# A change to a kernel

A Trainium2 kernel in raw Bass. Each change is traced through the code before it is run; then its result is given, and at the end why.

## The inputs

From the reference program:

~~~python
kernel_name = 'mk_gnn_ffn_d1_gnn_r8_321a0a'
~~~

The reference program's inputs, by name, type and shape:

~~~text
x: float32 [6250, 512]
src: int32 [106250]
dst: int32 [106250]
L0_gnn_W_self: float32 [512, 512]
L0_gnn_b_self: float32 [512]
L0_gnn_W_neigh: float32 [512, 512]
L0_gnn_gamma: float32 [512]
L0_gnn_beta: float32 [512]
L0_gnn_alpha: float32 []
L0_ffn_gate_weight: float32 [16, 512]
L0_ffn_w1: float32 [16, 256, 512]
L0_ffn_w2: float32 [16, 512, 256]
~~~

## The kernel

This version passes the check below. Parts that the changes do not touch are left out, as marked.

~~~python
import concourse.bass as bass
from concourse import mybir
from contextlib import ExitStack
P = 128
N, D, EXPERTS, FF = 6250, 512, 16, 256
EDGES = 106250
CHUNKS = D // P
TILES = -(-N // P)
TAIL = N - (TILES - 1) * P
HALF = 4
PARTS = -(-TILES // HALF)
UNROLL = 2 * HALF
ROUNDS = (TILES - 1) // UNROLL
GT = 4
GE_EDGES = GT * P
GROUPS = -(-EDGES // GE_EDGES)
GROUP_CHUNKS = -(-GROUPS // P)
STEPS = GROUPS + TILES
GRING = 4
BODY = 4
STEP_ROUNDS = STEPS // BODY
STEP_REST = STEPS - BODY * STEP_ROUNDS
HOTS = BODY
AHEAD = 4
BANKS = 2
# ... lines 26 to 39 stand in the diff
CREDIT = UNROLL
# ... lines 41 to 48 stand in the diff
def reuse(i, ring):
    return CREDIT - ring + i + 1
class Count:
    def __init__(self, eng, sem, start):
        self.eng, self.sem, self.start, self.n = eng, sem, start, 0
    def link(self, ins):
        ins.then_inc(self.sem, 1)
        self.n += 1
        self.eng.wait_ge(self.sem, self.start + self.n)
def part_tiles(q):
    return range(HALF * q, min(HALF * (q + 1), TILES))
def rows_of(i):
    return TAIL if i == TILES - 1 else P
def build(nc, x, src, dst, w_self, b_self, w_neigh, gamma, beta, alpha, gate_t, w1_t, w2_t, out):
    f32, f16, bf16, i32 = mybir.dt.float32, mybir.dt.float16, mybir.dt.bfloat16, mybir.dt.int32
    ALU = mybir.AluOpType
    ACT = mybir.ActivationFunctionType
    X = mybir.AxisListType.X
    ds = bass.ds
    ctx = ExitStack()
    with ctx:
        def sem(name):
            return ctx.enter_context(nc.semaphore(name))
        def sems(name, n):
            return [sem(f"{name}{i}") for i in range(n)]
        def sb(name, shape, dt=f32):
# ... lines 75 to 81 stand in the diff
        wparts = sb("wparts", [P, 2, 2, CHUNKS, D], f16)
        wsp, wnp = wparts[:, 0, :, :, :], wparts[:, 1, :, :, :]
        gwp = sb("gwp", [P, 2, CHUNKS, EXPERTS], f16)
        gammab = sb("gammab", [P, D])
        betab = sb("betab", [P, D])
        alphab = sb("alphab", [P, 1])
        alpha_less = sb("alpha_less", [P, 1])
        ident = sb("ident", [P, P])
        identh = sb("identh", [P, P], f16)
        identb = sb("identb", [P, P], bf16)
        ones = sb("ones", [P, P])
        before = sb("before", [P, EXPERTS + 1])
        before16 = sb("before16", [P, P], bf16)
        ones16 = sb("ones16", [P, P], bf16)
        onesh = sb("onesh", [P, 1], f16)
        kilo = sb("kilo", [P, P], f16)
        bparts = sb("bparts", [P, D], f16)
        shift = sb("shift", [EXPERTS, EXPERTS + 1])
# ... lines 100 to 106 stand in the diff
        first = sb("first", [P, TILES, EXPERTS], bf16)
        second = sb("second", [P, TILES, EXPERTS], bf16)
        top = sb("top", [P, 2, TILES])
        stats = sb("stats", [P, UNROLL, 6])
        mv = sb("mv", [P, 2 * UNROLL, 2])
# ... lines 112 to 120 left out
        WORK = 17920
        work = sb("work", [P, WORK])
        place = [0]
        def cut(words, start=None):
# ... lines 125 to 177 left out
        BT = BATCH[0][1]
        flatw = mixw[:, :, :, :].rearrange("p k t e -> p (k t e)")
        flats = stage[:, :, :].rearrange("p c n -> p (c n)")
        def wide_of(words):
            return words.rearrange("p (t e) -> p t e", e=EXPERTS)
        logit, cand, logit2 = (wide_of(flatw[:, n * BT * EXPERTS:(n + 1) * BT * EXPERTS]) for n in range(3))
        lead = flatw[:, 3 * BT * EXPERTS:3 * BT * EXPERTS + BT]
# ... lines 185 to 205 stand in the diff
        erow = gammab[:, 0:4 * SLOTS].rearrange("p (a k) -> p a k", a=4)
        w2 = cut(EXPERTS * 2 * D, 0).rearrange("p (e c n) -> p e c n", e=EXPERTS, c=2)
        mixt = cut(P).bitcast(bf16).rearrange("p (b n) -> p b n", b=2)
        yp = cut(D).bitcast(bf16).rearrange("p (a n) -> p a n", a=2)
# ... lines 210 to 212 left out
        after = old[:, STACKED:STACKED + 4 * 448].bitcast(f32)
# ... lines 214 to 216 left out
        zero = sb("zero", [P, D])
        y16 = mixw[0:EXPERTS, 1, :, :].rearrange("p t e -> p (t e)")[:, 0:D]
        ps = ctx.enter_context(nc.psum_tensor("ps", [P, 8, 512], f32))
        HBANK = 0
        def bank16(b, dt=f16):
            return ps[:, b, :].bitcast(dt)
        s_const, s_edge, s_pad = sem("s_const"), sem("s_edge"), sem("s_pad")
        s_wn, s_w = sem("s_wn"), sem("s_w")
        a_mv = sem("a_mv")
        a_x, a_st = sems("a_x", UNROLL), sems("a_st", HALF)
        a_stat, a_xs, a_t, a_hi, a_lo, a_mm, a_zhi, a_z = [sem(f"a_{n}") for n in ("stat", "xs", "t", "hi", "lo", "mm", "zhi", "z")]
        b_cmp, b_cnt, b_later, b_jb, b_hit, b_fin, b_idx, b_rel, b_row, b_done = [
            sem(f"b_{n}") for n in ("cmp", "cnt", "later", "jb", "hit", "fin", "idx", "rel", "row", "done")]
        w_max, w_tr, w_diag, w_bc, w_scale, w_hi, w_lo = [sem(f"w_{n}") for n in
                                                          ("max", "tr", "diag", "bc", "scale", "hi", "lo")]
        v_max, v_hi, v_lo = [sem(f"v_{n}") for n in ("max", "hi", "lo")]
        v_ld, v_ld2 = sem("v_ld"), sems("v_ld2", STAGES)
        c_g = sems("c_g", GRING)
# ... lines 235 to 245 stand in the diff
                                                               ("sum", "diag", "y", "ys", "rep", "yst")]
        g_ex, g_exd, g_soft, g_mixw, g_rt, g_rts, g_o, g_x, g_out = [sem(f"g_{n}") for n in
                                                                     ("ex", "exd", "soft", "mixw", "rt", "rts", "o", "x", "out")]
        f_back = sem("f_back")
        v_link, r_link, k_link, p_link, q_link = sem("v_link"), sem("r_link"), sem("k_link"), sem("p_link"), sem("q_link")
        def rounds(eng, body):
            with eng.Fori(0, ROUNDS) as it:
# ... lines 253 to 263 stand in the diff
            with eng.Fori(PARTS, LATE // BODY) as it:
                body(it, BODY, False)
            for it in range(LATE // BODY, STEP_ROUNDS):
                body(it, BODY, False, True)
# ... lines 268 to 270 left out
        block = ctx.enter_context(nc.Block())
        @block.sync
        def _(sp):
# ... lines 274 to 283 left out
            for a, t in ((src, srci), (dst, dsti)):
                for lo, hi in ((0, half), (half, whole)):
                    sp.dma_start(t[lo:hi, GROUP_CHUNKS - 1, :],
                                 a[early + lo * GE_EDGES:early + hi * GE_EDGES].rearrange("(p e) -> p e", e=GE_EDGES)).then_inc(s_edge, 16)
                sp.dma_start(t[whole:whole + 1, GROUP_CHUNKS - 1, 0:rest],
                             a[early + whole * GE_EDGES:EDGES].rearrange("(p e) -> p e", p=1)).then_inc(s_edge, 16)
            def load_x(i):
                r = rows_of(i)
                if i >= UNROLL:
                    sp.wait_ge(a_xs, i - UNROLL + 1)
                sp.dma_start(xin[0:r, i % UNROLL, :], x[i * P:i * P + r, :]).then_inc(a_x[i % UNROLL], 16)
# ... lines 295 to 305 left out
            def load_res(it, b, rows=P):
                sp.wait_ge(d_st[b % 2], 16 * (2 * it + b // 2 + 1))
                sp.nop(nofuse=True)
                sp.wait_ge(d_x2, HALF * it + b + 1)
                sp.dma_start(xl[0:rows, b % 2, :], x[ds((HALF * it + b) * P, rows), :]).then_inc(d_x[b % 2], 16)
            def load_w1(it, b):
                j = HALF * it + b
                sp.wait_ge(v_max, j + 1)
                sp.dma_start(stage[:, :, :].rearrange("p c n -> p (c n)"), w1_t[ds(j * P, P), :]).then_inc(v_ld, 16)
            def store_x1(it, b, rows=P):
                sp.wait_ge(d_x1, HALF * it + b + 1)
                sp.dma_start(x1_d[ds((HALF * it + b) * P, rows), :], xl[0:rows, b % 2, :]).then_inc(d_st[b % 2], 16)
            def load_raw(e):
                if e >= STAGES:
# ... lines 320 to 325 stand in the diff
                        sp.wait_ge(c_mm, TILES)
                        for e in range(STAGES):
                            load_raw(e)
                    if b + 1 < HALF:
                        load_res(it, b + 1)
                    else:
                        load_res(it + 1, 0, TAIL if then_tail else P)
# ... lines 333 to 338 stand in the diff
            load_res(0, 0)
            with sp.Fori(0, EXPERTS // HALF) as it:
                gnn(it, True)
            with sp.Fori(EXPERTS // HALF, LAST - 1) as it:
# ... lines 343 to 373 stand in the diff
            def store_out(it, n, rows):
                for b in range(n):
                    i = UNROLL * it + b
                    sp.wait_ge(g_x, ready(i))
                    sp.dma_start(out[ds(i * P, rows), :], slots[0:rows, ds(i, 1), :]).then_inc(g_out, 16)
# ... lines 379 to 381 left out
        def _(pool):
            ln = Count(pool, p_link, 0)
            loose = dict(allow_small_or_imprecise_dtypes=True)
# ... lines 385 to 391 left out
            ln.link(pool.affine_select(out=ident[:, :], in_=ones[:, :], compare_op=ALU.is_equal, fill=0.0, base=0,
                                       pattern=[[-1, P]], channel_multiplier=1))
            pool.iota(bounds[:, :], pattern=[[P, TILES - 1]], base=P, channel_multiplier=0, **loose)
            pool.iota(kvals[:, :], pattern=[[1, STEPS]], base=0, channel_multiplier=0, **loose).then_inc(s_const, 1)
            pool.memset(onesh[:, :], 1.0)
            pool.memset(kilo[:, :], SCALE)
            pool.memset(zero[:, :], 0.0)
            pool.memset(top[:, :, :], 0.0)
# ... lines 400 to 409 stand in the diff
                               pattern=[[1, P]], channel_multiplier=-1)
            pool.affine_select(out=shift[:, :], in_=ones[0:EXPERTS, 0:EXPERTS + 1], compare_op=ALU.is_equal, fill=0.0,
# ... lines 412 to 423 stand in the diff
                at, c = slice(q * HALF, q * HALF + n), slice(c0, c0 + n)
                v, g, f = (a[:, HALF:2 * HALF] for a in (var, guess, fix))
                pool.wait_ge(a_mv, q - 1)
                ln.link(pool.tensor_scalar(v, mv[:, c0:c0 + HALF, 1], EPS, None, ALU.add))
                ln.link(pool.tensor_scalar(g.bitcast(i32), v.bitcast(i32), -0.5, float(0x5f3759df), ALU.mult, ALU.add))
# ... lines 429 to 438 left out
                pool.tensor_scalar(gb[r, c], nmr[r, at], SCALE, None, ALU.mult).then_inc(a_stat, 1)
# ... lines 440 to 446 left out
            for g in range(GROUPS):
                if g >= GRING:
                    at = pool.value_load(finrow[0:1, g - GRING:g - GRING + 1], min_val=HOTS + 1, max_val=HOTS + STEPS)
                    pool.wait_ge(c_step, at)
                    pool.nop(nofuse=True)
                for w in range(GT):
                    t = GT * g + w
# ... lines 454 to 471 stand in the diff
                last = pool.tensor_tensor(mixw[:, k, :, :], pickd[:, :, :], wide(k), ALU.mult)
            lq = Count(pool, q_link, 0)
            lq.link(last)
            pool.tensor_tensor(mixw[:, 0, :, :], mixw[:, 0, :, :], mixw[:, 1, :, :], ALU.add).then_inc(g_mixw, 1)
        @block.scalar
        def _(act):
# ... lines 478 to 480 left out
            for to, what in ((ws[:, :, :], w_self.rearrange("(c p) n -> p c n", p=P)),
# ... lines 482 to 484 left out
                act.dma_start(to, what).then_inc(s_w, 16)
# ... lines 486 to 505 left out
            act.wait_ge(w_scale, 1)
# ... lines 507 to 509 left out
            for i in range(TILES):
# ... lines 511 to 517 left out
                if i == SELF_AT[2]:
                    act.wait_ge(w_scale, 2)
# ... lines 520 to 526 left out
            def distance(k, par):
                for w in range(GT):
                    last = act.activation(away[:, par, w, :], iota_row[:, :], ACT.Abs, bias=negd[:, ds(GT * k + w, 1)])
                last.then_inc(c_away, 1)
            def one_hots(k, slot):
                act.wait_ge(c_away, k + 1)
# ... lines 533 to 535 left out
            def take_self(i):
                rows = rows_of(i)
                act.wait_ge(c_mm, i + 1)
                act.activation(slots[0:rows, i, :], ps[0:rows, 5 + i % 2, :], ACT.Copy,
                               scale=wscale[0:rows, 5:6]).then_inc(c_self, 1)
            def take_turned(i):
                r = rows_of(i)
                act.wait_ge(d_t2, i + 1)
                if i >= 2:
                    act.wait_ge(d_lg, i - 1)
                act.copy(x2t[:, i % 2, :, :, 0:r], chunks16(bank16(4), r)).then_inc(d_xt, 1)
            def body(it, n, sides, late=False):
                for s in range(n):
                    k = BODY * it + s
# ... lines 550 to 556 stand in the diff
            distance(0, 0)
            distance(1, 1)
            one_hots(0, 0)
# ... lines 560 to 566 left out
            steps(act, body)
            act.wait_ge(w_scale, 3)
            def w1_high(e):
# ... lines 570 to 584 stand in the diff
                act.dma_start(slots[0:rows, ds(i, 1), :], x1_d[ds(i * P, rows), :].unsqueeze(1)).then_inc(f_back, 16)
            def hidden(it, loads):
                for b in range(RING):
                    k = RING * it + b
                    act.wait_ge(f_pre, RING + k + 1)
# ... lines 590 to 603 left out
            def mix(it, n, rows):
                for b in range(n):
# ... lines 606 to 608 left out
                    act.copy(mixt[:, b % 2, 0:rows], ps[:, 1 + b % 2, 0:rows]).then_inc(g_rts, 1)
            rounds(act, mix)
        @block.tensor
        def _(pe):
# ... lines 613 to 615 left out
            pe.sem_inc(f_mm, RING)
            pe.sem_inc(f_t, len(BY_PE))
# ... lines 618 to 620 left out
            def most(n, cols, bank, turns):
                pe.wait_ge(w_max, turns)
                pe.transpose(ps[0:n, bank, 0:P], cols, ident[:, :]).then_inc(w_tr, 1)
            def spread(n, bank, turns):
                pe.wait_ge(w_diag, turns)
                pe.matmul(ps[:, bank, 256:256 + 2 * n], ones[0:n, :], wpow[0:n, 4:4 + 2 * n], start=True, stop=True).then_inc(w_bc, 1)
# ... lines 627 to 644 left out
            def tiles_of_steps():
                pe.wait_ge(b_later, 1)
                pe.matmul(ps[:, 7, 0:STEPS], ones[0:NJ, :], later[0:NJ, :], start=True, stop=True).then_inc(b_jb, 1)
# ... lines 648 to 670 left out
            def project(i):
# ... lines 672 to 675 left out
                split_mm(ps[0:r, 2 + i % 2, :], lambda a, c: xt[:, i, a, c, 0:r], lambda w, c: wnp[:, w, c, :],
                         CHUNKS).then_inc(a_mm, 1)
# ... lines 678 to 687 left out
            def side(i):
                rows = rows_of(i)
                pe.wait_ge(c_self, i + 1)
                to = ps[0:rows, 5 + i % 2, :]
# ... lines 692 to 699 left out
            zero16 = zero[:, :].bitcast(f16)
# ... lines 701 to 703 left out
            def step(it, s):
                k = BODY * it + s
                both = pe.value_load(steprow[0:1, ds(k, 1)], min_val=TILE_FIELD * 2 * GRING + 1,
                                     max_val=TILE_FIELD * (GROUPS - 1 + 2 * GRING) + TILES)
                tile, group = both & (TILE_FIELD - 1), both >> 2
                bank, at = both & (BANKS - 1), (group & (16 * (GRING - 1))) * (GT * 2 * D // 16)
# ... lines 710 to 717 left out
                for w in range(GT):
                    last = pe.matmul(ps[:, BANKS:2 * BANKS, 0:1][:, ds(bank, 1), 0], hot[:, s, w, :], onesh[:, :], start=False, stop=True,
                                     skip_group_check=True)
# ... lines 721 to 723 left out
            def turn_x2(i):
                r = rows_of(i)
                pe.wait_ge(d_x2, 2 + i + 1)
# ... lines 727 to 730 left out
                last.then_inc(d_t2, 1)
            def gate(i):
                r, b = rows_of(i), i % 2
                pe.wait_ge(d_xt, i + 1)
                at = i % BT * EXPERTS
                split_mm(ps[0:r, 6 + i // BT, at:at + EXPERTS], lambda a, c: x2t[:, b, a, c, 0:r], lambda w, c: gwp[:, w, c, :],
                         CHUNKS).then_inc(d_lg, 1)
# ... lines 738 to 751 stand in the diff
                for s in range(n):
                    step(it, s)
                    k = BODY * it + s
                    if sides and k + AHEAD < TILES:
                        side(k + AHEAD)
                    if late and k > LATE:
                        turn_x2(k - LATE - 1)
                        if k > LATE + 1:
# ... lines 760 to 782 stand in the diff
                k = RING * it + b
                e = pe.value_load(expk[0:1, ds(k, 1)], min_val=0, max_val=EXPERTS - 1)
                if b in BY_PE:
                    pe.wait_ge(f_xt, len(BY_PE) * (it + 1) + BY_PE.index(b) + 1)
                else:
                    pe.wait_ge(f_x[b], 16 * (it + 1))
                pe.wait_ge(f_pre, k + 1)
                for c in range(CHUNKS):
                    both, high = w1[:, ds(e, 1), c, :, :], w1[:, ds(e, 1), c, 0, :]
                    pe.matmul(ps[:, HBANK + b, :].rearrange("p (u a n) -> p u a n", u=1, a=2), xft[:, b, 0, c, :], both,
                              start=c == 0, stop=c == CHUNKS - 1, skip_group_check=True)
                    last = pe.matmul(ps[:, HBANK + b, FF:2 * FF].unsqueeze(1), xft[:, b, 1, c, :], high,
                                     start=False, stop=c == CHUNKS - 1, skip_group_check=True)
# ... lines 796 to 805 stand in the diff
                    if b + 1 in BY_PE:
                        turn(it, b + 1)
                    hidden(it, b)
            pe.wait_ge(f_acc, RING + SLOTS)
            for c in range(FF // P):
# ... lines 811 to 844 left out
        def _(dve):
# ... lines 846 to 848 left out
            dve.sem_inc(d_x2, 2)
            dve.sem_inc(f_acc, RING)
            dve.sem_inc(f_pre, RING)
            dve.sem_inc(f_xt, len(BY_PE))
# ... lines 853 to 864 left out
            def powers(n, bank, to, turns):
# ... lines 866 to 874 left out
                dve.tensor_scalar(w[:, 4 + n:4 + 2 * n], ident[0:n, 0:n], w[:, 1:2], None, ALU.mult).then_inc(w_diag, 1)
                dve.wait_ge(w_bc, turns)
                dve.tensor_copy(wscale[:, to:to + n], ps[:, bank, 256:256 + n])
                dve.tensor_copy(wscale[:, 4 + to:4 + to + n], ps[:, bank, 256 + n:256 + 2 * n]).then_inc(w_scale, 1)
# ... lines 879 to 927 left out
            def scales_of(q):
                tiles = part_tiles(q)
# ... lines 930 to 942 left out
                at = slice(q * HALF, q * HALF + n)
# ... lines 944 to 1014 left out
            count = ln.n
            LINKS = 38
            def gnn(it, b, rows=P, maxima=False, tail=False):
                j, bank = HALF * it + b, (b + 1) % BANKS
                r = slice(0, rows)
                ln = Count(dve, k_link, j * LINKS)
                if tail:
                    dve.wait_ge(c_step, HOTS + STEPS)
# ... lines 1023 to 1025 left out
                slot, share, up1, shift1 = slots[r, ds(j, 1), :], inv[r, ds(j, 1)], rstd1[r, ds(j, 1)], nmr[r, ds(j, 1)]
# ... lines 1027 to 1034 left out
                dve.memset(ps[:, bank, :], 0.0).then_inc(c_ev, 1)
# ... lines 1036 to 1052 left out
                hi, lo = slots16[r, ds(j, 1), 0:D], slots16[r, ds(j, 1), D:2 * D]
                dve.tensor_scalar(x2f[r, :], x1, mean, unit, ALU.subtract, ALU.mult)
                ln.link(dve.tensor_scalar(hi, x1.unsqueeze(1), mean, unit, ALU.subtract, ALU.mult))
                dve.tensor_tensor(lo, x2f[r, :].unsqueeze(1), hi, ALU.subtract).then_inc(d_x2, 1)
# ... lines 1057 to 1067 left out
                    gnn(it, b)
            for b in range(HALF - 1):
                gnn(LAST - 1, b)
            def route(n):
# ... lines 1072 to 1077 stand in the diff
                col = t0 % BT * EXPERTS
                ln.link(dve.tensor_copy(logit[r, m, :], ps[r, 6 + t0 // BT, col:col + tiles * EXPERTS].rearrange("p (b e) -> p b e", b=tiles)))
                for k, (vals, pickd) in enumerate(((logit, first), (logit2, second))):
                    best = top[r, k, at]
                    ln.link(dve.tensor_reduce(best, vals[r, m, :], X, ALU.max))
# ... lines 1083 to 1089 left out
                masked = dve.tensor_tensor(mask[r, m, :], first[r, at, :], second[r, at, :], ALU.add)
                if tiles > 1:
# ... lines 1092 to 1095 left out
                    while span < tiles:
                        dve.tensor_copy(run[then][:, 0:span, :], run[now][:, 0:span, :])
                        masked = dve.tensor_tensor(run[then][:, span:tiles, :], run[now][:, span:tiles, :],
                                                   run[now][:, 0:tiles - span, :], ALU.add)
                        now, then, span = then, now, 2 * span
                        if span < tiles:
                            ln.link(masked)
# ... lines 1103 to 1175 stand in the diff
            dve.tensor_tensor(top[:, 1, :], top[:, 1, :], top[:, 0, :], ALU.mult).then_inc(g_soft, 1)
            count += ln.n
            def gather(it, b):
                k = RING * it + b
                e = dve.value_load(expk[0:1, ds(k, 1)], min_val=0, max_val=EXPERTS - 1)
                dve.wait_ge(f_acc, RING + k)
                dve.wait_ge(f_hid, k + 1)
                dve.tensor_tensor(sums[:, ds(e, 1), :], sums[:, ds(e, 1), :], hid[:, b:b + 1, :], ALU.add).then_inc(f_acc, 1)
            dve.wait_ge(e_done, 1)
            dve.wait_ge(f_zero, 1)
            def evict(it, b):
                n = BY_PE.index(b)
                dve.wait_ge(f_t, len(BY_PE) * (it + 1) + n + 1)
                dve.wait_ge(f_mm, RING * it + b + 1)
                dve.tensor_copy(xft[:, b, :, :, :], chunks16(bank16(6 + n), P)).then_inc(f_xt, 1)
            def halves(it, b):
                k = RING * it + b
                dve.wait_ge(f_mm, RING + k + 1)
                dve.wait_ge(f_acc, k + 1)
                dve.tensor_reduce(hid[:, b, :], ps[:, HBANK + b, :].rearrange("p (a n) -> p n a", a=2), X, ALU.add).then_inc(f_pre, 1)
# ... lines 1196 to 1205 left out
            dve.wait_ge(f_mm, RING + SLOTS)
# ... lines 1207 to 1225 left out
            dve.tensor_scalar(y16[0:EXPERTS, :], ps[0:EXPERTS, 0, :], es[0:EXPERTS, 5:6], None, ALU.mult).then_inc(g_ys, 1)
# ... lines 1227 to 1242 left out
            def mix(it, n, rows):
                for b in range(n):
# ... lines 1245 to 1247 left out
                    dve.tensor_tensor(slot, slot, ps[0:rows, 3 + b % 2, :].unsqueeze(1), ALU.add).then_inc(g_x, 1)
# ... lines 1249 to 1270 left out
~~~

## The check

Each version is built for the chip and then run in the instruction-level simulator with its race detector on. The run must end, and the outputs must be finite and agree with the reference within bounds. A version can fail by a data race, a semaphore race, a deadlock, NaN or inf, wrong values, a read of memory that it has not written, or a refusal by the build. The simulator fills memory that was never written with NaN and refuses most reads of bytes that still belong to an earlier tile.

## Change 1, to the kernel above

~~~diff
--- before.py
+++ after.py
@@ -26,14 +26,18 @@
 TILE_FIELD = 64
 ZBITS = 18
 LIST_AT = (2, 5, 10, 14)
-HELD = 8
+HELD = 14
+SUMS = 8
 LIST_TILES = 16
 SELF_AT = (17, 19, 21, 23, 25)
 SLOTS = -(-2 * N // P) + EXPERTS
 RING = 6
 BY_PE = (2, 5)
-CAP = (TILES + 1) * P
-DUMMY = EXPERTS * CAP
+MAPPED = 14
+MAPS = 2 * TILES // MAPPED
+BLOCK = 16
+BLOCKS = -(-TILES // BLOCK)
+NOWHERE = (P - 1) * P
 SCALE = 1024.0
 TOP = 2.0 ** 13
 EPS = 1e-5
@@ -41,8 +45,10 @@
 STAGES = 3
 BATCH = ((0, 32), (32, 16), (48, 1))
 LATE = STEPS - TILES
+POS_AT = ((5, 0), (0, 0), (0, 16 * EXPERTS))
 assert LATE % BODY == 0 and sum(n for _, n in BATCH) == TILES
 assert STEP_REST == 1 and TILES == HALF * (PARTS - 1) + 1 and BODY == HALF
+assert HELD - SUMS == RING and SLOTS <= P - 1
 assert TILES == UNROLL * ROUNDS + 1 and SLOTS % RING == 0 and BODY * PARTS <= STEPS
 def ready(i):
     return CREDIT + i + 1
@@ -75,7 +81,8 @@
             return ctx.enter_context(nc.sbuf_tensor(name, shape, dt))
         table = nc.dram_tensor("table", [N, 2 * D], f16).ap()
         x1_d = nc.dram_tensor("x1_d", [TILES * P, D], f32).ap()
-        bucket = nc.dram_tensor("bucket", [DUMMY + P + 16 * GRING, 2 * D], f16).ap()
+        x2_d = nc.dram_tensor("x2_d", [1 + N, 2 * D], f16).ap()
+        spare = nc.dram_tensor("spare", [16 * GRING, 2 * D], f16).ap()
         slots = sb("slots", [P, TILES, D])
         slots16 = slots[:, :, :].bitcast(f16)
         xt = slots16.rearrange("p t (a c n) -> p t a c n", a=2, c=CHUNKS)
@@ -100,7 +107,9 @@
         iota_row = sb("iota_row", [P, P])
         iota_p = sb("iota_p", [P, GROUP_CHUNKS])
         pick = sb("pick", [P, EXPERTS])
-        ecap = sb("ecap", [P, EXPERTS])
+        token = sb("token", [P, BLOCKS * BLOCK])
+        iota16 = sb("iota16", [P, P], f16)
+        kbase = sb("kbase", [EXPERTS, EXPERTS])
         rstd1 = sb("rstd1", [P, TILES])
         nmr = sb("nmr", [P, TILES])
         inv = sb("inv", [P, TILES])
@@ -185,21 +194,32 @@
         mask = wide_of(flatw[:, 0:BT * EXPERTS // 2].bitcast(bf16))
         run = [wide_of(flatw[:, a * BT * EXPERTS // 2:(a + 1) * BT * EXPERTS // 2].bitcast(bf16)) for a in (4, 5)]
         prod = cand
-        spot = wide_of(flats[:, 0:BT * EXPERTS])
-        rowf = flats[:, BT * EXPERTS:BT * EXPERTS + 2 * BT].rearrange("p (k t) -> p k t", k=2)
-        row = sb("row", [P, 2, TILES], i32)
-        total = sb("total", [P, EXPERTS], bf16)
+        spot = logit2
+        totals = sb("totals", [P, len(BATCH), EXPERTS], bf16)
+        after_w1 = [CHUNKS * EXPERTS * FF]
+        def cut_w(words):
+            after_w1[0] += words
+            return work[:, after_w1[0] - words:after_w1[0]]
+        rowf = cut_w(2 * TILES).rearrange("p (k t) -> p k t", k=2)
+        row, row_hi, row_lo = (cut_w(2 * TILES).bitcast(i32) for _ in range(3))
+        lof = cut_w(2 * TILES)
+        hi16 = cut_w(TILES).bitcast(f16)
+        met = cut_w(P)
+        idxf = cut_w(P)
+        spread_of = slots[:, 0:TILES // 2 + 1, :].rearrange("p t n -> p (t n)").bitcast(f16)
+        hots_hi, hots_lo = (spread_of[:, n * 2 * TILES * P:(n + 1) * 2 * TILES * P].rearrange("p (j n) -> p j n", j=2 * TILES)
+                            for n in range(2))
         w1 = cut(CHUNKS * EXPERTS * FF, 0).bitcast(f16).rearrange("p (e c a n) -> p e c a n", e=EXPERTS, c=CHUNKS, a=2)
         hid = cut(RING * FF, CHUNKS * EXPERTS * FF).rearrange("p (b n) -> p b n", b=RING)
         old = wparts[:, :, :, :, :].rearrange("p w a c n -> p (w a c n)")
         stage2 = old.bitcast(f32)[:, 0:STAGES * CHUNKS * FF].rearrange("p (b c n) -> p b c n", b=STAGES, c=CHUNKS)
         x2t = old[:, STAGES * 2 * CHUNKS * FF:STAGES * 2 * CHUNKS * FF + 4 * D].rearrange("p (b a c n) -> p b a c n", b=2, a=2, c=CHUNKS)
         xft = old[:, 0:RING * 2 * D].rearrange("p (b a c n) -> p b a c n", b=RING, a=2, c=CHUNKS)
-        xf = old[:, RING * 2 * D:(RING + len(BY_PE)) * 2 * D].rearrange("p (b n) -> p b n", b=len(BY_PE))
-        sums = slots[:, TILES - HELD:TILES, :].rearrange("p t (h f) -> p (t h) f", f=FF)
-        rowk = betab[0:1, 0:SLOTS].bitcast(i32)
+        xf = slots16[:, TILES - HELD:TILES - SUMS, :]
+        sums = slots[:, TILES - SUMS:TILES, :].rearrange("p t (h f) -> p (t h) f", f=FF)
+        idx2 = betab[:, 2 * SLOTS:3 * SLOTS].bitcast(i32)
+        kbaseb = betab[:, 3 * SLOTS:3 * SLOTS + EXPERTS]
         expk = betab[0:1, SLOTS:2 * SLOTS].bitcast(i32)
-        fillrow = sb("fillrow", [1, EXPERTS], i32)
         es = sb("es", [P, 8])
         steps49 = sb("steps49", [EXPERTS, TILES])
         reach = sb("reach", [EXPERTS + 1, SLOTS])
@@ -235,11 +255,10 @@
         c_step, c_away, c_hot, c_ev, c_mm, c_self = [sem(f"c_{n}") for n in ("step", "away", "hot", "ev", "mm", "self")]
         d_x, d_st = sems("d_res", 2), sems("d_st", 2)
         d_x1, d_x2, d_t2, d_xt = [sem(f"d_{n}") for n in ("x1", "x2", "t2", "xt")]
-        d_lg, d_mask, d_pos, d_row = [sem(f"d_{n}") for n in ("lg", "mask", "pos", "row")]
-        d_sc = [[sems(f"d_sc{par}{k}", HALF) for k in range(2)] for par in range(2)]
-        e_cnt, e_n, e_base, e_reach, e_list, e_done, e_fill = [sem(f"e_{n}") for n in
-                                                               ("cnt", "n", "base", "reach", "list", "done", "fill")]
-        f_x = sems("f_x", RING)
+        d_lg, d_mask, d_pos, d_x2st, d_zero = [sem(f"d_{n}") for n in ("lg", "mask", "pos", "x2st", "zero")]
+        i_row, i_lo, i_low, i_map, i_met, i_turn, i_idx = [sem(f"i_{n}") for n in ("row", "lo", "low", "map", "met", "turn", "idx")]
+        e_cnt, e_n, e_base, e_reach, e_list, e_done = [sem(f"e_{n}") for n in ("cnt", "n", "base", "reach", "list", "done")]
+        f_x, f_g = sems("f_x", RING), sems("f_g", RING)
         f_zero, f_t, f_xt, f_mm, f_pre, f_hid, f_acc = [sem(f"f_{n}") for n in ("zero", "t", "xt", "mm", "pre", "hid", "acc")]
         g_w2 = sems("g_w2", 4)
         g_sum, g_diag, g_y, g_ys, g_rep, g_yst = [sem(f"g_{n}") for n in
@@ -253,11 +272,6 @@
                 body(it, UNROLL, P)
             body(ROUNDS, 1, TAIL)
         LAST = PARTS - 1
-        def scattered(eng):
-            for par in range(2):
-                for k in range(2):
-                    for b in range(HALF):
-                        eng.wait_ge(d_sc[par][k][b], 16 * (1 + len(range(HALF * par + b, TILES, UNROLL))))
         def steps(eng, body):
             for it in range(PARTS):
                 body(it, BODY, True)
@@ -320,6 +334,11 @@
                     sp.wait_ge(v_lo, e - STAGES + 1)
                 sp.dma_start(stage2[:, e % STAGES, :, :].rearrange("p c n -> p (c n)"), w1_t[e * P:(e + 1) * P, :]
                              ).then_inc(v_ld2[e % STAGES], 16)
+            def store_x2(it, b, rows=P):
+                j = HALF * it + b
+                sp.wait_ge(d_x2, 2 + j + 1)
+                sp.nop(nofuse=True)
+                sp.dma_start(x2_d[ds(j * P + 1, rows), :].unsqueeze(1), slots16[0:rows, ds(j, 1), :]).then_inc(d_x2st, 16)
             def gnn(it, maxima, then_tail=False):
                 for b in range(HALF):
                     if then_tail and b == 1:
@@ -333,6 +352,7 @@
                     if maxima:
                         load_w1(it, b)
                     store_x1(it, b)
+                    store_x2(it, b)
             sp.wait_ge(w_lo, 2)
             for b in range(HALF):
                 sp.wait_ge(a_st[b], 16 * len(range(b, TILES, HALF)))
@@ -343,31 +363,20 @@
                 gnn(it, False)
             gnn(LAST - 1, False, then_tail=True)
             store_x1(LAST, 0, TAIL)
+            store_x2(LAST, 0, TAIL)
             for e in range(STAGES, EXPERTS):
                 load_raw(e)
-            sp.wait_ge(e_cnt, 1)
-            scattered(sp)
             sp.wait_ge(v_lo, EXPERTS)
-            sp.wait_ge(e_n, 1)
-            zeros = zero[:, :].bitcast(f16)
-            for e in range(0, EXPERTS, 2):
-                at = sp.value_load(fillrow[0:1, e:e + 1], min_val=e * CAP, max_val=e * CAP + N)
-                sp.dma_start(bucket[ds(at, P), :], zeros).then_inc(e_fill, 16)
-            sp.wait_ge(e_fill, 16 * EXPERTS)
-            sp.wait_ge(e_done, 1)
+            sp.wait_ge(d_lg, TILES)
             with sp.Fori(0, SLOTS // RING) as it:
                 for b in range(RING):
-                    k = RING * it + b
-                    at = sp.value_load(rowk[0:1, ds(k, 1)], min_val=0, max_val=DUMMY)
-                    if b in BY_PE:
-                        n = BY_PE.index(b)
-                        sp.wait_ge(f_t, len(BY_PE) * it + n + 1)
-                        sp.dma_start(xf[:, n, :], bucket[ds(at, P), :]).then_inc(f_x[b], 16)
-                    else:
+                    if b not in BY_PE:
+                        k = RING * it + b
+                        sp.wait_ge(f_g[b], 16 * (it + 1))
+                        sp.nop(nofuse=True)
                         sp.wait_ge(f_mm, k + 1)
                         sp.nop(nofuse=True)
-                        sp.dma_start_transpose(xft[:, b, :, :, :].rearrange("p a c n -> p (a c) n"), bucket[ds(at, P), :]
-                                               ).then_inc(f_x[b], 16)
+                        sp.dma_start_transpose(xft[:, b, :, :, :].rearrange("p a c n -> p (a c) n"), xf[:, b, :]).then_inc(f_x[b], 16)
             sp.wait_ge(f_mm, SLOTS + RING)
             for e in range(EXPERTS):
                 sp.dma_start(w2[:, e, :, :], w2_t[e, :, :].rearrange("(c p) n -> p c n", p=P)).then_inc(g_w2[e // 4], 16)
@@ -400,10 +409,12 @@
             pool.memset(first[:, :, :], 0.0)
             pool.memset(second[:, :, :], 0.0)
             pool.iota(pick[:, :], pattern=[[-1, EXPERTS]], base=EXPERTS, channel_multiplier=0, **loose)
-            pool.iota(ecap[:, :], pattern=[[CAP, EXPERTS]], base=0, channel_multiplier=0, **loose)
+            pool.iota(token[:, :].rearrange("p (b t) -> p b t", b=BLOCKS), pattern=[[0, BLOCKS], [P, BLOCK]], base=1,
+                      channel_multiplier=1, **loose)
             pool.iota(steps49[:, :], pattern=[[P, TILES]], base=0, channel_multiplier=0, **loose)
             pool.tensor_copy(identh[:, :], ident[:, :])
             pool.tensor_copy(identb[:, :], ident[:, :])
+            pool.tensor_copy(iota16[:, :], iota_row[:, :])
             pool.affine_select(out=before[:, :], in_=ones[:, 0:EXPERTS + 1], compare_op=ALU.is_gt, fill=0.0, base=0,
                                pattern=[[1, EXPERTS + 1]], channel_multiplier=-1)
             pool.affine_select(out=before16[:, :], in_=ones16[:, :], compare_op=ALU.is_gt, fill=0.0, base=0,
@@ -412,12 +423,9 @@
                                base=-1, pattern=[[1, EXPERTS + 1]], channel_multiplier=-1).then_inc(s_const, 1)
             pool.wait_ge(s_const, 2)
             for n, s in enumerate(c_g):
-                pool.dma_start(bucket[DUMMY + P + 16 * n:DUMMY + P + 16 * (n + 1), :],
+                pool.dma_start(spare[16 * n:16 * (n + 1), :],
                                zero[16 * n:16 * (n + 1), :].bitcast(f16)).then_inc(s, 16 * GT)
-            share = P // (4 * HALF)
-            for n, done in enumerate(d_sc[0][0] + d_sc[0][1] + d_sc[1][0] + d_sc[1][1]):
-                pool.dma_start(bucket[DUMMY + n * share:DUMMY + (n + 1) * share, :],
-                               zero[n * share:(n + 1) * share, :].bitcast(f16)).then_inc(done, 16)
+            pool.dma_start(x2_d[0:1, :], zero[0:1, :].bitcast(f16)).then_inc(d_zero, 16)
             def scales_of(q):
                 tiles = part_tiles(q)
                 n, r, c0 = len(tiles), slice(0, rows_of(tiles[-1])), q % 2 * HALF
@@ -454,18 +462,27 @@
                     pool.indirect_dma_start(
                         out=gath[:, g % GRING, w, :], out_offset=None, in_=table[:, :],
                         in_offset=bass.IndirectOffsetOnAxis(ap=idx_all[:, t:t + 1], axis=0)).then_inc(c_g[g % GRING], 16)
-            for n, (t0, count) in enumerate(BATCH):
-                pool.wait_ge(d_row, n + 1)
-                pool.nop(nofuse=True)
-                for i in range(t0, t0 + count):
-                    r = rows_of(i)
-                    for k in range(2):
-                        pool.indirect_dma_start(
-                            out=bucket[:, :], in_=slots16[0:r, i, :], in_offset=None,
-                            out_offset=bass.IndirectOffsetOnAxis(ap=row[0:r, k, i:i + 1], axis=0),
-                        ).then_inc(d_sc[i // HALF % 2][k][i % HALF], 16)
-            scattered(pool)
+            pool.wait_ge(d_zero, 16)
+            pool.wait_ge(d_t2, TILES)
+            pool.wait_ge(d_x2st, 16 * TILES)
             pool.memset(sums[:, :, :], 0.0).then_inc(f_zero, 1)
+            pool.wait_ge(i_row, 1)
+            for n in range(MAPS):
+                for j in range(n * MAPPED + MAPPED // 2, (n + 1) * MAPPED):
+                    t = j % TILES
+                    last = pool.tensor_scalar(hots_lo[:, j, :], iota_row[:, :], lof[:, j:j + 1], token[:, t:t + 1], ALU.is_equal, ALU.mult)
+                last.then_inc(i_low, 1)
+            pool.wait_ge(i_idx, 1)
+            for k in range(SLOTS):
+                it, b = divmod(k, RING)
+                if it:
+                    if b in BY_PE:
+                        pool.wait_ge(f_t, len(BY_PE) * it + BY_PE.index(b) + 1)
+                    else:
+                        pool.wait_ge(f_x[b], 16 * it)
+                pool.indirect_dma_start(
+                    out=xf[:, b, :], out_offset=None, in_=x2_d[:, :],
+                    in_offset=bass.IndirectOffsetOnAxis(ap=idx2[:, k:k + 1], axis=0)).then_inc(f_g[b], 16)
             pool.wait_ge(g_soft, 1)
             wide = lambda k: top[:, k, :].unsqueeze(2).to_broadcast([P, TILES, EXPERTS])
             for k, pickd in enumerate((first, second)):
@@ -550,7 +567,7 @@
                     act.wait_ge(c_hot, k + 2)
                     distance(k + 3, (s + 3) % 2)
                     one_hots(k + 2, (s + 2) % HOTS)
-                    if late:
+                    if late and k < STEPS - 1:
                         take_turned(k - LATE)
                     if sides and k + AHEAD < TILES:
                         take_self(k + AHEAD)
@@ -570,15 +587,12 @@
                 act.wait_ge(v_ld2[e % STAGES], 16 * (e // STAGES + 1))
                 act.activation(w1[:, e, :, 0, :], stage2[:, e % STAGES, :, :], ACT.Copy, scale=wscale[:, 3:4]).then_inc(v_hi, 1)
             for e in range(EXPERTS):
+                if e == STAGES:
+                    take_turned(TILES - 1)
                 w1_high(e)
             act.wait_ge(g_ex, 1)
             act.activation(top[:, 1, :], top[:, 1, :], ACT.Exp, scale=wscale[:, 6:7]).then_inc(g_exd, 1)
-            act.wait_ge(e_cnt, 1)
-            act.wait_ge(e_n, 1)
-            scattered(act)
-            for e in range(1, EXPERTS, 2):
-                at = act.value_load(fillrow[0:1, e:e + 1], min_val=e * CAP, max_val=e * CAP + N)
-                act.dma_start(bucket[ds(at, P), :], zero[:, :].bitcast(f16)).then_inc(e_fill, 16)
+            act.wait_ge(i_map, 1)
             for b in range(2):
                 act.wait_ge(d_st[b], 16 * (1 + len(range(b, TILES, 2))))
             def load_x1(i, rows):
@@ -738,14 +752,16 @@
             def place(n):
                 count, r = BATCH[n][1], rows_of(BATCH[n][0] + BATCH[n][1] - 1)
                 wide = count * EXPERTS
+                bank, at = POS_AT[n]
+                to = ps[0:r, bank, at:at + wide]
                 pe.wait_ge(d_mask, n + 1)
-                last = pe.matmul(ps[0:r, 5, 0:wide], before16[0:r, 0:r], mask[0:r, 0:count, :].rearrange("p b e -> p (b e)"),
+                last = pe.matmul(to, before16[0:r, 0:r], mask[0:r, 0:count, :].rearrange("p b e -> p (b e)"),
                                  start=True, stop=False)
                 if n:
-                    last = pe.matmul(ps[0:r, 5, 0:wide], ones16[:, 0:r], total[:, :].unsqueeze(1).to_broadcast([P, count, EXPERTS]),
+                    last = pe.matmul(to, ones16[:, 0:r], totals[:, n - 1, :].unsqueeze(1).to_broadcast([P, count, EXPERTS]),
                                      start=False, stop=count == 1)
                 if count > 1:
-                    last = pe.matmul(ps[0:r, 5, 0:wide], ones16[:, 0:r], run[1][:, 0:count, :].rearrange("p b e -> p (b e)"),
+                    last = pe.matmul(to, ones16[:, 0:r], run[1][:, 0:count, :].rearrange("p b e -> p (b e)"),
                                      start=False, stop=True)
                 last.then_inc(d_pos, 1)
             def body(it, n, sides, late=False):
@@ -760,23 +776,32 @@
                             gate(k - LATE - 2)
                     if late and k == STEPS - 2:
                         most(1, wmax[:, 2:3], 5, 3)
-                        place(0)
             steps(pe, body)
             spread(1, 5, 3)
             gate(TILES - 2)
+            pe.wait_ge(w_scale, 3)
+            place(0)
             turn_x2(TILES - 1)
             place(1)
             gate(TILES - 1)
             place(2)
-            pe.wait_ge(d_row, len(BATCH))
-            pe.matmul(ps[0:EXPERTS, 6, 0:1], total[:, :], ones16[:, 0:1], start=True, stop=True)
-            pe.matmul(ps[0:1, 7, 0:EXPERTS], ones16[:, 0:1], total[:, :], start=True, stop=True).then_inc(e_cnt, 1)
+            pe.matmul(ps[0:EXPERTS, 2, 0:1], totals[:, len(BATCH) - 1, :], ones16[:, 0:1], start=True, stop=True).then_inc(e_cnt, 1)
             pe.wait_ge(e_n, 1)
-            pe.matmul(ps[0:EXPERTS + 1, 6, 1:2], before[0:EXPERTS, :], es[0:EXPERTS, 1:2], start=True, stop=True)
-            pe.matmul(ps[0:EXPERTS + 1, 7, 0:1], shift[:, :], es[0:EXPERTS, 1:2], start=True, stop=True).then_inc(e_base, 1)
+            pe.matmul(ps[:, 3, 0:EXPERTS], ones[0:EXPERTS, :], kbase[:, :], start=True, stop=True)
+            pe.matmul(ps[0:EXPERTS + 1, 3, 64:65], before[0:EXPERTS, :], es[0:EXPERTS, 1:2], start=True, stop=True).then_inc(e_base, 1)
             pe.wait_ge(e_reach, 1)
-            pe.matmul(ps[:, 0, 0:SLOTS], ones[0:EXPERTS + 1, :], reach[:, :], start=True, stop=True)
-            pe.matmul(ps[0:1, 1, 0:SLOTS], es[0:EXPERTS + 1, 3:4], reach[:, :], start=True, stop=True).then_inc(e_list, 1)
+            pe.matmul(ps[:, 3, 128:128 + SLOTS], ones[0:EXPERTS + 1, :], reach[:, :], start=True, stop=True).then_inc(e_list, 1)
+            pe.matmul(ps[:, 4, :], zero16[:, 0:P], zero16[:, 0:D], start=True, stop=True, skip_group_check=True)
+            for n in range(MAPS):
+                pe.wait_ge(i_low, n + 1)
+                pe.wait_ge(i_lo, n + 1)
+                for j in range(n * MAPPED, (n + 1) * MAPPED):
+                    block = j % TILES // BLOCK
+                    last = pe.matmul(ps[0:SLOTS, 4, block * P:(block + 1) * P], hots_hi[:, j, 0:SLOTS], hots_lo[:, j, :],
+                                     start=False, stop=True, skip_group_check=True)
+            last.then_inc(i_map, 1)
+            pe.wait_ge(i_met, 1)
+            pe.transpose(ps[:, 5, 0:SLOTS], idxf[0:SLOTS, :], ident[0:SLOTS, 0:SLOTS]).then_inc(i_turn, 1)
             pe.wait_ge(v_lo, EXPERTS)
             pe.wait_ge(e_done, 1)
             def hidden(it, b):
@@ -796,10 +821,10 @@
                 last.then_inc(f_mm, 1)
             def turn(it, b):
                 n = BY_PE.index(b)
-                pe.wait_ge(f_x[b], 16 * (it + 1))
+                pe.wait_ge(f_g[b], 16 * (it + 1))
                 pe.wait_ge(f_xt, len(BY_PE) * it + n + 1)
                 for j in range(2 * CHUNKS):
-                    last = pe.transpose(bank16(6 + n)[:, j * P:(j + 1) * P], xf[:, n, j * P:(j + 1) * P], identh[:, :])
+                    last = pe.transpose(bank16(6 + n)[:, j * P:(j + 1) * P], xf[:, b, j * P:(j + 1) * P], identh[:, :])
                 last.then_inc(f_t, 1)
             with pe.Fori(0, SLOTS // RING) as it:
                 for b in range(RING):
@@ -1072,6 +1097,8 @@
                 t0, tiles = BATCH[n]
                 rows = rows_of(t0 + tiles - 1)
                 r, m, at = slice(0, rows), slice(0, tiles), slice(t0, t0 + tiles)
+                if n:
+                    dve.wait_ge(d_pos, n)
                 dve.wait_ge(d_lg, t0 + tiles)
                 wide = lambda a: a.unsqueeze(2).to_broadcast([rows, tiles, EXPERTS])
                 over = lambda a: a[r, :].unsqueeze(1).to_broadcast([rows, tiles, EXPERTS])
@@ -1103,73 +1130,90 @@
                     if now == 0:
                         ln.link(masked)
                         masked = dve.tensor_copy(run[1][:, 0:tiles, :], run[0][:, 0:tiles, :])
-                masked.then_inc(d_mask, 1)
-                dve.wait_ge(d_mask, n + 1)
+                ln.link(masked)
+                grown = totals[:, n, :]
+                if tiles > 1:
+                    ln.link(dve.tensor_tensor(grown, run[1][:, tiles - 1, :], mask[:, tiles - 1, :], ALU.add))
+                else:
+                    ln.link(dve.memset(grown, 0.0))
+                    ln.link(dve.tensor_copy(grown[r, :], mask[r, 0, :]))
+                if n:
+                    ln.link(dve.tensor_tensor(grown, grown, totals[:, n - 1, :], ALU.add))
+                dve.nop(nofuse=True).then_inc(d_mask, 1)
             def rows_to(n):
                 t0, tiles = BATCH[n]
                 rows = rows_of(t0 + tiles - 1)
                 r, m, at = slice(0, rows), slice(0, tiles), slice(t0, t0 + tiles)
+                bank, col = POS_AT[n]
                 over = lambda a: a[r, :].unsqueeze(1).to_broadcast([rows, tiles, EXPERTS])
-                dve.wait_ge(d_pos, n + 1)
-                ln.link(dve.tensor_tensor(spot[r, m, :], ps[r, 5, 0:tiles * EXPERTS].rearrange("p (b e) -> p b e", b=tiles),
-                                          over(ecap), ALU.add))
-                if n == 0:
-                    ln.link(dve.tensor_tensor(total[r, :], run[1][r, tiles - 1, :], mask[r, tiles - 1, :], ALU.add))
-                elif tiles > 1:
-                    ln.link(dve.tensor_tensor(total[r, :], total[r, :], run[1][r, tiles - 1, :], ALU.add))
-                    ln.link(dve.tensor_tensor(total[r, :], total[r, :], mask[r, tiles - 1, :], ALU.add))
-                else:
-                    ln.link(dve.tensor_tensor(total[r, :], total[r, :], mask[r, 0, :], ALU.add))
+                ln.link(dve.tensor_tensor(spot[r, m, :], ps[r, bank, col:col + tiles * EXPERTS].rearrange("p (b e) -> p b e", b=tiles),
+                                          over(kbaseb), ALU.add))
                 for k, pickd in enumerate((first, second)):
                     ln.link(dve.tensor_tensor(prod[r, m, :], pickd[r, at, :], spot[r, m, :], ALU.mult))
-                    ln.link(dve.tensor_reduce(rowf[r, k, m], prod[r, m, :], X, ALU.add))
-                dve.tensor_copy(row[r, :, at], rowf[r, :, m]).then_inc(d_row, 1)
-                dve.wait_ge(d_row, n + 1)
+                    ln.link(dve.tensor_reduce(rowf[r, k, at], prod[r, m, :], X, ALU.add))
             ln = Count(dve, v_link, count)
             dve.wait_ge(v_max, EXPERTS + 1)
             dve.tensor_reduce(wmax[:, 2:3], wmax[:, 3:3 + EXPERTS], X, ALU.max).then_inc(w_max, 1)
             route(0)
             gnn(LAST - 1, HALF - 1)
-            rows_to(0)
             powers(1, 5, 3, 3)
             gnn(LAST, 0, TAIL, tail=True)
             route(1)
-            rows_to(1)
             route(2)
-            rows_to(2)
             def w1_low(e):
                 dve.wait_ge(v_hi, e + 1)
                 dve.scalar_tensor_tensor(w1[:, e, :, 1, :], stage2[:, e % STAGES, :, :], wscale[:, 3:4], w1[:, e, :, 0, :],
                                          ALU.mult, ALU.subtract).then_inc(v_lo, 1)
-            for e in range(EXPERTS):
-                w1_low(e)
-            count += ln.n
-            ln = Count(dve, v_link, count)
             E1 = EXPERTS + 1
             dve.wait_ge(e_cnt, 1)
-            ln.link(dve.tensor_copy(es[0:EXPERTS, 0:1], ps[0:EXPERTS, 6, 0:1]))
-            ln.link(dve.tensor_tensor(fillrow[0:1, :], ps[0:1, 7, 0:EXPERTS], ecap[0:1, :], ALU.add))
+            ln.link(dve.tensor_copy(es[0:EXPERTS, 0:1], ps[0:EXPERTS, 2, 0:1]))
             ln.link(dve.tensor_scalar(steps49[:, :], steps49[:, :], es[0:EXPERTS, 0:1], None, ALU.is_lt))
-            dve.tensor_reduce(es[0:EXPERTS, 1:2], steps49[:, :], X, ALU.add).then_inc(e_n, 1)
+            ln.link(dve.tensor_reduce(es[0:EXPERTS, 1:2], steps49[:, :], X, ALU.add))
+            dve.tensor_scalar(kbase[:, :], before[0:EXPERTS, 0:EXPERTS], es[0:EXPERTS, 1:2], float(P), ALU.mult, ALU.mult).then_inc(e_n, 1)
+            dve.wait_ge(c_away, STEPS + 3)
+            ln.link(dve.memset(rowf[:, :, :], float(NOWHERE)))
             dve.tensor_tensor(top[:, 1, :], top[:, 1, :], top[:, 0, :], ALU.subtract).then_inc(g_ex, 1)
+            w1_low(0)
+            dve.wait_ge(e_base, 1)
+            ln.link(dve.tensor_copy(kbaseb, ps[:, 3, 0:EXPERTS]))
+            dve.tensor_copy(es[0:E1, 2:3], ps[0:E1, 3, 64:65])
+            for n in range(len(BATCH)):
+                rows_to(n)
+            flat_row = rowf.rearrange("p k t -> p (k t)")
+            ln.link(dve.tensor_copy(row, flat_row))
+            ln.link(dve.tensor_scalar(row_hi, row, 7, None, ALU.logical_shift_right))
+            ln.link(dve.tensor_scalar(row_lo, row, P - 1, None, ALU.bitwise_and))
+            ln.link(dve.tensor_copy(hi16, row_hi))
+            dve.tensor_copy(lof, row_lo).then_inc(i_row, 1)
+            dve.wait_ge(i_row, 1)
+            dve.tensor_scalar(reach[:, :], iota_row[0:E1, 0:SLOTS], es[0:E1, 2:3], None, ALU.is_ge).then_inc(e_reach, 1)
+            dve.wait_ge(d_x2st, 16 * TILES)
+            for n in range(MAPS):
+                some = slice(n * MAPPED, (n + 1) * MAPPED)
+                dve.tensor_tensor(hots_hi[:, some, :], iota16[:, :].unsqueeze(1).to_broadcast([P, MAPPED, P]),
+                                  hi16[:, some].unsqueeze(2).to_broadcast([P, MAPPED, P]), ALU.is_equal)
+                for j in range(n * MAPPED, n * MAPPED + MAPPED // 2):
+                    t = j % TILES
+                    last = dve.tensor_scalar(hots_lo[:, j, :], iota_row[:, :], lof[:, j:j + 1], token[:, t:t + 1], ALU.is_equal, ALU.mult)
+                last.then_inc(i_lo, 1)
+            dve.wait_ge(i_map, 1)
+            ln.link(dve.tensor_copy(idxf[0:SLOTS, :], ps[0:SLOTS, 4, 0:P]))
+            for block in range(1, BLOCKS):
+                found = ps[0:SLOTS, 4, block * P:(block + 1) * P]
+                ln.link(dve.tensor_scalar(met[0:SLOTS, :], found, 0.0, float(block * BLOCK * P), ALU.is_gt, ALU.mult))
+                ln.link(dve.tensor_tensor(idxf[0:SLOTS, :], idxf[0:SLOTS, :], met[0:SLOTS, :], ALU.add))
+                added = dve.tensor_tensor(idxf[0:SLOTS, :], idxf[0:SLOTS, :], found, ALU.add)
+                if block + 1 < BLOCKS:
+                    ln.link(added)
+            added.then_inc(i_met, 1)
+            dve.wait_ge(i_turn, 1)
+            dve.tensor_copy(idx2, ps[:, 5, 0:SLOTS]).then_inc(i_idx, 1)
+            dve.wait_ge(e_list, 1)
+            dve.tensor_scalar(expk[0:1, :], ps[0:1, 3, 128:128 + SLOTS], float(EXPERTS), -1.0, ALU.min, ALU.add).then_inc(e_done, 1)
+            for e in range(1, EXPERTS):
+                w1_low(e)
             ln.link(dve.tensor_scalar(es[0:EXPERTS, 4:5], es[0:EXPERTS, 0:1], 1.0, None, ALU.max))
             dve.reciprocal(es[0:EXPERTS, 5:6], es[0:EXPERTS, 4:5])
-            dve.wait_ge(e_base, 1)
-            dve.tensor_copy(es[0:E1, 2:3], ps[0:E1, 6, 1:2])
-            ln.link(dve.tensor_scalar(es[0:E1, 3:4], ps[0:E1, 7, 0:1], -float(P), float(CAP), ALU.mult, ALU.add))
-            dve.tensor_scalar(reach[:, :], iota_row[0:E1, 0:SLOTS], es[0:E1, 2:3], None, ALU.is_ge).then_inc(e_reach, 1)
-            dve.wait_ge(e_list, 1)
-            past = erow[:, 0, :]
-            ln.link(dve.tensor_copy(past, ps[:, 0, 0:SLOTS]))
-            one, two, three = erow[0:1, 1, :], erow[0:1, 2, :], erow[0:1, 3, :]
-            dve.tensor_scalar(expk[0:1, :], past[0:1, :], float(EXPERTS), -1.0, ALU.min, ALU.add)
-            dve.tensor_scalar(two, past[0:1, :], float(EXPERTS), None, ALU.is_gt)
-            ln.link(dve.scalar_tensor_tensor(one, iota_row[0:1, 0:SLOTS], float(P), ps[0:1, 1, 0:SLOTS], ALU.mult, ALU.add))
-            dve.tensor_scalar(one, one, -float(CAP), None, ALU.add)
-            ln.link(dve.tensor_scalar(three, two, -1.0, 1.0, ALU.mult, ALU.add))
-            ln.link(dve.tensor_tensor(one, one, three, ALU.mult))
-            dve.scalar_tensor_tensor(rowk[0:1, :], two, float(DUMMY), one, ALU.mult, ALU.add).then_inc(e_done, 1)
-            scattered(dve)
             dve.wait_ge(g_exd, 1)
             ln.link(dve.tensor_scalar(top[:, 0, :], top[:, 1, :], 1.0, None, ALU.add))
             ln.link(dve.reciprocal(top[:, 0, :], top[:, 0, :]))
~~~

### Trace

1. Hunks in order.
- Constants: HELD 8→14, SUMS=8, MAPPED=14, MAPS=98//14=7, BLOCK=16, BLOCKS=4, NOWHERE=16256; CAP and DUMMY go. POS_AT puts positions in banks 5, 0, 0.
- DRAM: `bucket` becomes `x2_d` [6251, 1024] and `spare`.
- SBUF: `token`, `iota16`, `kbase`, `totals` arrive; `ecap`, `row`, `total`, `fillrow` go. Views over `work`, `slots`, `betab` change.
- Semaphores: d_x2st, d_zero, i_*, f_g arrive; d_row, d_sc, e_fill and `scattered` go.
- SP: `store_x2`, a transpose from `xf`, no fills.
- Pool: token table, half of `hots_lo`, gathers instead of scatters.
- ACT: the last `take_turned` moves, the fills go.
- PE: `place` moves, map matmuls in bank 4, an index transpose in bank 5.
- DVE: `route` builds totals, `rows_to` moves, new index arithmetic, `w1_low` is split.

2. Numbers. TILES=49, TAIL=106, GROUPS=208, STEPS=257, LATE=208, SLOTS=98+16=114. Asserts: 14-8=6=RING, 114<=127, 114%6=0. `x2_d` tile j takes rows 128j+1 onward; tile 48 with 106 rows ends at row 6250, the last row. Row 0 is zeroed by Pool under d_zero.

3. Space. The new tensors are 256+256+64+96 bytes per partition; 64+392+16+64 leave. Growth is about 136 bytes, and the total cannot be formed. Semaphores: 18 go and 15 come.

4. Do the views fit? `cut_w` starts at word 16384 and takes 5·98+49+128+128=795 words; `work` has 1536 there. `spread_of` is 25·1024=25600 halves and needs 2·98·128=25088. `betab` ends use at 3·114+16=358 of 512. `xf` is tiles 35 to 40, `sums` 41 to 48. All are disjoint where they live together.

5. Is `rowf` written over `negd` while ACT still reads it? DVE waits `c_away` 260, the last distance. DVE has also already passed `e_cnt`, which PE gives after gate(48), which waits d_xt 49 from `take_turned(TILES - 1)`. That ACT instruction stands after every distance, and ACT is strict FIFO. `hid` reuses the words only after e_done, later than every map read.

6. Does moving `take_turned(48)` deadlock? In the steps ACT turns k-208 for k=208..255, tiles 0..47. PE after the steps: spread needs w_diag from DVE powers, which waits w_tr and stands behind route(0) and gnn(47). gate(47) needs d_xt 48, given at k=255. Then w_scale 3 and place(0) with d_mask 1. DVE goes on to gnn(48), so d_x2 reaches 51 and turn_x2(48) runs. ACT reaches tile 48 after w1_high(0..2), whose loads SP issues in the `then_tail` round. d_xt 49 follows. No cycle.

7. Routes and places. route(1) waits d_pos 1, so PE has read `mask` and `run` before they are overwritten; route(2) waits d_pos 2. PE order is place(0), turn, place(1), gate(48), place(2): route(1) needs d_lg 48, given before; route(2) needs d_lg 49, given before place(2) needs d_mask 3. The d_mask increment sits on a nop, a sequencer instruction; by the Trainium skill's PSUM page such an increment is no completion signal. But `ln.link(masked)` and every `grown` write are followed by waits on v_link, so the data has landed.

8. Totals. Batch 0: run[31]+mask[31], an exclusive prefix plus the last tile. Batch 1 adds totals[0]. Batch 2 clears all partitions, copies 106 rows and adds totals[1]. Sums stay at most 49, exact in bf16. e_cnt multiplies totals[2] by ones, giving expert counts.

9. Banks. place(0) writes bank 5 after w_scale 3, so `powers` has read it. place(1) writes bank 0 after d_mask 2, later than gnn(47), whose bank is (3+1)%2=0. place(2) starts at column 256; its `first_mm` clears bits of bank 0, but place(1)'s group is finished and data is kept. Bank 2 is used after all gnn work. Bank 3 takes three results at 0, 64, 128; the third waits e_reach, after DVE read the first two. Bank 4 is zeroed after gate(48), hence after ACT read it. Bank 5 is rewritten after i_met. Hidden's banks 0 to 5 open after e_done, after the last read of each.

10. Index arithmetic. kbase[e',e]=128·n for e>e'; the ones matmul sums it into each expert's slot base. spot = position + base, at most 14591, so hi<=113. Partitions 106 up of tile 48 keep 16256, hi=127, outside `0:SLOTS`. token is 1+p+128·(t%16), at most 2048, exact in f16. PE adds hi one-hot times token into block t//16, with four blocks of 128 columns filling 512. Bits in bank 4 were all set by the zero matmul, so the `start=False` products add. Each slot is hit by one block at most, so idxf = found + 2048·block = 1+128t+p. Empty slots give 0, the zero row.

11. Halves of the map. Group 0: DVE fills hots_hi 0..13 and hots_lo 0..6, Pool hots_lo 7..13; group 6 ends at 97. PE waits both i_lo and i_low at n+1. Pool reads `lof` after i_row. `token` and `iota16` are written on Pool before the s_const 2 increment. `iota_row`'s writer is left out.

12. Are x2 tiles overwritten early? Pool waits d_t2 49 and d_x2st 784 before `sums` and its hots; DVE is behind e_cnt, hence turn_x2(48), and waits d_x2st 784 as well. 784 is the whole total, so no other increments can satisfy it. ACT's reload into `slots` waits i_map, after PE read the hots. Which tiles it reloads when, with HELD=14, is in left-out lines.

13. SP order. Each gnn(b) issues the next load first, then store_x1 and store_x2(j) under d_x2 j+3, meaning gnn j finished; the next load needs the same progress. load_raw(3) needs v_lo 1, from w1_low(0) right after e_cnt. load_raw(4) waits until after e_done; nothing on the route to e_done needs it, as ACT only blocks in w1_high(4) after tile 48 is turned. Then v_hi, v_lo and v_ld2 alternate to 16. g_ex precedes the ACT exponent, g_exd follows.

14. Ring. Gather k=6 waits f_x[0] 16; k=8 waits f_t 2·1+0+1=3, with start value 2, the turn of slot 2. Last trip it=18, b=5: f_t 38, the turn of slot 107. SP's transpose k waits f_g and f_mm k+1, start 6, so slot k-6 is done. PE turn(it,2) needs gather 6it+2, which needs only earlier transposes. One gather per f_g is in flight. `xft` over `stage2` opens at v_lo 16.

15. Operands. `xf[:, b, :]` is a 2-byte [128,1024] SBUF source; the Trainium skill's DMA page requires an SBUF destination, HWDGE and 2-byte data, and names SBUF↔SBUF transposes. Plain gathers beside it form no second transposing stream. Pool's new ops touch no PSUM; each DVE op takes one PSUM tensor. Integer shift and mask run on i32.

16. Weighing. No printed line gives a fault. The riskiest access is the hots written over x2 in `slots`, closed by `dve.wait_ge(d_x2st, 16 * TILES)` with e_cnt. What is left is the unseen reload schedule and the builder's view of the SBUF transpose source. The forecast is a pass.

Verdict before the run: it passes the check (chance of passing: 77 in 100).

### Result

The version passed the check. It also gave the right result on a Trainium2 chip.

## Why change 1 passed

A near version failed with a data race:

~~~text
PsumBankConflict: PSUM bank conflict (core 0): DVE READ(ps) and the earlier PE WRITE(ps) both use PSUM bank 5, partitions 0-31, and nothing orders them: the earlier instruction is PE instruction #5454 and engine DVE is only synchronized with PE instructions through #5452.
Prior Instruction I-22675 :  PE Matmult out=[dt.float32@ps_set+2560:[[4096, 128], [1, 512]]] in=[dt.bfloat16@mixw_set+2560:[[3136, 128], [1, 512]], dt.bfloat16@ones16_set:[[128, 128], [1, 128]]] start_tensor_calc=False stop_tensor_calc=True tile_size=(128, 128) tile_position=(0, 0)  update:S[d_pos]++1
[cut]
~~~

From that version to this one:

~~~diff
--- before.py
+++ after.py
@@ -82,5 +82,5 @@
         table = nc.dram_tensor("table", [N, 2 * D], f16).ap()
         x1_d = nc.dram_tensor("x1_d", [TILES * P, D], f32).ap()
-        x2_d = nc.dram_tensor("x2_d", [1 + TILES * P, 2 * D], f16).ap()
+        x2_d = nc.dram_tensor("x2_d", [1 + N, 2 * D], f16).ap()
         spare = nc.dram_tensor("spare", [16 * GRING, 2 * D], f16).ap()
         slots = sb("slots", [P, TILES, D])
@@ -338,4 +338,5 @@
                 j = HALF * it + b
                 sp.wait_ge(d_x2, 2 + j + 1)
+                sp.nop(nofuse=True)
                 sp.dma_start(x2_d[ds(j * P + 1, rows), :].unsqueeze(1), slots16[0:rows, ds(j, 1), :]).then_inc(d_x2st, 16)
             def gnn(it, maxima, then_tail=False):
@@ -373,4 +374,5 @@
                         k = RING * it + b
                         sp.wait_ge(f_g[b], 16 * (it + 1))
+                        sp.nop(nofuse=True)
                         sp.wait_ge(f_mm, k + 1)
                         sp.nop(nofuse=True)
@@ -775,8 +777,9 @@
                     if late and k == STEPS - 2:
                         most(1, wmax[:, 2:3], 5, 3)
-                        place(0)
             steps(pe, body)
             spread(1, 5, 3)
             gate(TILES - 2)
+            pe.wait_ge(w_scale, 3)
+            place(0)
             turn_x2(TILES - 1)
             place(1)
@@ -789,4 +792,5 @@
             pe.wait_ge(e_reach, 1)
             pe.matmul(ps[:, 3, 128:128 + SLOTS], ones[0:EXPERTS + 1, :], reach[:, :], start=True, stop=True).then_inc(e_list, 1)
+            pe.matmul(ps[:, 4, :], zero16[:, 0:P], zero16[:, 0:D], start=True, stop=True, skip_group_check=True)
             for n in range(MAPS):
                 pe.wait_ge(i_low, n + 1)
@@ -795,6 +799,5 @@
                     block = j % TILES // BLOCK
                     last = pe.matmul(ps[0:SLOTS, 4, block * P:(block + 1) * P], hots_hi[:, j, 0:SLOTS], hots_lo[:, j, :],
-                                     start=j < TILES and j % BLOCK == 0, stop=j % TILES == min(TILES, BLOCK * (block + 1)) - 1,
-                                     skip_group_check=True)
+                                     start=False, stop=True, skip_group_check=True)
             last.then_inc(i_map, 1)
             pe.wait_ge(i_met, 1)
~~~

The easiest place to break was PSUM bank 5. It holds the transposed maxima at `ps[0:n, bank, 0:P]`, then the `spread` result at columns 256 to 257, and, as already before the change, the result of `place(0)`, which covers all 512 columns.

In the kernel before the change `rows_to(0)`, with its `dve.wait_ge(d_pos, n + 1)`, stood ahead of `powers(1, 5, 3, 3)`, so DVE was ordered behind `place(0)`. The change moves `rows_to` far later, and that order is gone.

The near version still issued `place(0)` right after `most(1, wmax[:, 2:3], 5, 3)`. Its message names the matmul from `mixw` and `ones16` that increments `d_pos`, in bank 5: the closing matmul of `place(0)`. The DVE read is not named; it is likely the read in `powers`, whose first lines are left out, since DVE was synchronized only through #5452, likely the transpose.

This version moves `place(0)` behind `spread(1, 5, 3)` and puts `pe.wait_ge(w_scale, 3)` before it. That count comes on the last copy of `powers`, so its bank reads are over. The move behind `spread` also stops `spread` from writing columns 256 and 257 over positions (not run). The deciding rule, one bank for one engine at a time unless ordered, stands in the message; the PSUM page states it per bank and quadrant.

The trace in hindsight. Step 9 decided it: "place(0) writes bank 5 after w_scale 3, so `powers` has read it." Step 16 instead ranked the `hots` over x2 in `slots` as riskiest; the near run shows bank 5 was the place that broke.

Step 3 is false: "64+392+16+64 leave". The old `total` held 16 bf16 values, 32 bytes, so 552 bytes leave, 672 come, and growth is 120 bytes, not "about 136".

Steps 5, 11 and 12 rested partly on left-out lines: the place of `negd`, the writer of `iota_row`, and the reload of `slots`. The pass settles the reload and the build's acceptance of the SBUF transpose source for this run; the chip's right result supports both there.

To carry over. When a change moves a consumer that also ordered two uses of one PSUM bank, look for the wait that now separates the other engine's reads from the next matmul into that bank.
